# A change to a kernel

A Trainium2 kernel in raw Bass for eight cores. Each change is traced through the code before it is run; then its result is given, and at the end why.

## The inputs

From the reference program:

~~~python
kernel_name = 'mk_adj_preln_d4_adj_r2_ec4d1a'
~~~

The reference program's inputs, by name, type and shape, before any split over the cores:

~~~text
x: float32 [8, 1024, 128]
adj: int32 [8, 1024, 1024]
nodemask: float32 [8, 1024]
L0_gnn_weight: float32 [3, 128, 128]
L0_gnn_w_ih: float32 [384, 128]
L0_gnn_w_hh: float32 [384, 128]
L0_gnn_b_ih: float32 [384]
L0_gnn_b_hh: float32 [384]
L1_gnn_Wq: float32 [128, 128]
L1_gnn_Wk: float32 [128, 128]
L1_gnn_Wv: float32 [128, 128]
L1_gnn_Wo: float32 [128, 128]
L1_gnn_bo: float32 [128]
L2_gnn_W: float32 [128, 128]
L2_gnn_a: float32 [256, 1]
L3_gnn_W: float32 [128, 128]
L3_gnn_a: float32 [256, 1]
~~~

## The kernel

This version passes the check below. Parts that the changes do not touch are left out, as marked.

~~~python
from contextlib import ExitStack
from itertools import zip_longest
import concourse.bass as bass
from concourse import mybir
F32, BF16, F16, I32 = mybir.dt.float32, mybir.dt.bfloat16, mybir.dt.float16, mybir.dt.int32
ACT = mybir.ActivationFunctionType
ALU = mybir.AluOpType
P = 128
G, N, D = 8, 1024, 128
T = N // P
HALF = N // 2
TH = T // 2
LAYERS = 3
HEADS, HD = 8, 16
PAIRS = HEADS // 2
SLOT = 32
PARTS = 3
Q_BLOCKS = (0, 0, 1)
K_BLOCKS = (1, 0, 0)
ROWS = HD * len(Q_BLOCKS)
TOPS = 2
GROUP = P // 2
REST = HD * 2 * (PAIRS - 1)
# ... lines 24 to 26 left out
LAG = T // 2
UNIT_STEPS = T * PAIRS + LAG
AHEAD = 3
SLOPE = 0.2
EPS = 1e-5
NO_EDGE = -float(2 ** 100)
# ... lines 33 to 45 left out
PROBS = 16
OW = 132
GRU_COLS = {"ident": P, "wih_t": 3 * D, "w0_t": LAYERS * D, "whh_t": 3 * D, "bih": 3, "bhh": 3}
LATE_COLS = {"gat_wt": 2 * D, "gat_a": 4, "gat_arep": 4 * P, "wq": P + REST, "wk": P + REST, "wv": D, "wo": D,
             "wo_last": 2 * D, "bo": D, "slot_sum": P, "row_parts": 3}
def columns_of(tile, widths):
    at = 0
# ... lines 53 to 55 left out
def build(nc, x, adj, adj_t, nodemask, gru_pack, late_pack, gat_w, out):
    with ExitStack() as ctx:
        def sb(name, shape, dt=F32):
            return ctx.enter_context(nc.sbuf_tensor(name, shape, dt))
# ... lines 60 to 63 left out
        ident_s, wih_s, w0t_s, whh_s, bih_s, bhh_s = columns_of(gru_s, GRU_COLS)
        w0t_s = w0t_s.rearrange("p (l d) -> p l d", l=LAYERS)
        gwt_s, ga_s, garep_s, wq_s, wk_s, wv_s, wo_s, wo_last_s, bo_s, slotsum_s, rowparts_s = columns_of(late_s, LATE_COLS)
# ... lines 67 to 74 left out
        identb_s = sb("identb_s", [P, P], BF16)
        minus_s = sb("minus_s", [PARTS, P], BF16)
        alone_col = sb("alone_col", [P, T], BF16)
        alone_row = sb("alone_row", [1, N], BF16)
        top_parts = sb("top_parts", [P, T, PARTS], BF16)
        top_row = sb("top_row", [PARTS, N], BF16)
        mask_s = sb("mask_s", [P, T])
# ... lines 82 to 87 stand in the diff
        top_units = sb("top_units", [TOPS, N], F16)
        rowsq = sb("rowsq", [P, 2])
        bound = sb("bound", [P, 2])
        grow = sb("grow", [P, 2])
        product = sb("product", [P, 1])
        shrink = sb("shrink", [P, 1])
        hsum = sb("hsum", [P, 2])
        vsum = sb("vsum", [1, HEADS, HD])
        vrest = sb("vrest", [1, HEADS, HD])
        vparts = sb("vparts", [1, PARTS, HEADS, SLOT], BF16)
        vsum_rows = sb("vsum_rows", [PARTS, HEADS, SLOT], BF16)
        edge01 = sb("edge01", [P, T, N], F16)
        noedge = sb("noedge", [P, T, N], BF16)
        noedge_t = sb("noedge_t", [P, T, N], BF16)
        stage = sb("stage", [P, STAGES, N], I32)
        xs = sb("xs", [P, T, D])
        xn = sb("xn", [P, T, D])
        hT = sb("hT", [P, N])
        stats = sb("stats", [P, T, 6])
        mv = sb("mv", [P, T, 2])
        rstd = sb("rstd", [P, T])
        var = sb("var", [P, T])
        minus_half = sb("minus_half", [P, T])
        h_parts = sb("h_parts", [P, 2, N], F16)
        work = sb("work", [P, PROBS, HALF])
        q_rows = sb("q_rows", [P, PAIRS, N], F16)
        k_rows = sb("k_rows", [P, PAIRS, N], F16)
        qp = sb("qp", [P, 2, N], F16)
        kp = sb("kp", [P, 2, N], F16)
        vp = sb("vp", [P, T, HEADS, SLOT])
        rowmax = sb("rowmax", [P, PAIRS, 2 * T])
# ... lines 119 to 123 left out
        first_hi = stage[:, 5, :].bitcast(F16).rearrange("p (i n) -> p i n", i=4)
# ... lines 125 to 131 left out
        psum = ctx.enter_context(nc.psum_tensor("banks", [P, 8, HALF], F32))
        halves = (slice(0, HALF), slice(HALF, N))
        quarters = (slice(0, HALF // 2), slice(HALF // 2, HALF))
        def two_banks(k):
            return psum[:, k:k + 2, :].rearrange("p a b -> p (a b)")
        workn = work[:, :, :].rearrange("p (a b) n -> p a (b n)", b=2)
# ... lines 138 to 144 left out
        f1row = qp[:, :, :].rearrange("p a n -> p (a n)").bitcast(F32)
        qmask_s, kmask_s, kunit_s = (rowparts_s[:, i:i + 1] for i in range(3))
        w_rows = {0: wq_s, 1: wk_s}
        gy, gp = work[:, 0:YBUFS, :], work[:, YBUFS:YBUFS + GBUFS, :]
        gup, gexp = work[:, 12:14, :], work[:, 14:16, :]
# ... lines 150 to 153 left out
        last_sums, spread = 7, (4, 5, 6, 7)
        def score_bank(u):
            return (4, 7)[u % 2] if u < T else (4, 7, 5, 6)[u % 4]
        def sums(k, half):
            b = (bank_b, bank_a)[half][k][0]
            return psum[:, b:b + 2, 0:2 * OW].rearrange("p b (t c) -> p b t c", c=OW)
# ... lines 160 to 166 stand in the diff
                 "hs_ready hnat_ready hi_ready lo_ready agg_ready aggT_ready hn_ready r_ready "
# ... lines 168 to 174 stand in the diff
                 "gpv_step gout_ready elu_out result_ready mask_in divided ctx_in rcp_ready spread_ready last_divided wo_ready gfold_ready").split()
        S = {n: sem(n) for n in names}
        stage_in = [sem(f"stage_in{k}") for k in range(STAGES)]
        stage_used = [sem(f"stage_used{k}") for k in range(STAGES)]
        max_in = [sem(f"max_in{u}") for u in range(UNITS)]
        def row_uses(unit):
            hp, half = divmod(unit, 2)
            return [("row", unit, hp, half * TH + i, a) for i in range(TH) for a in range(2)]
        lead_uses = row_uses(0) + [("max", 0)] + row_uses(1)[:AHEAD]
        step_uses = row_uses(1)[AHEAD:]
        for unit in range(2, UNITS):
            rows = row_uses(unit)
            step_uses += rows[:1] + [("max", unit - 1)] + rows[1:]
        step_uses += [("max", UNITS - 1)] + [("sum", hp) for hp in range(PAIRS - 1)]
        slot_order = lead_uses + step_uses + [("sum", PAIRS - 1), ("wo",)]
        slot_at = {u: n for n, u in enumerate(slot_order)}
        def slot_bank(n):
            return 2 * (n % 2)
        def streams(step):
            at = [(half, *divmod(step - half * LAG, T)) for half in range(2)]
            return [(half, hp, kt) for half, hp, kt in at if step >= half * LAG and hp < PAIRS]
        jobs = [(step, half, hp, kt, a) for step in range(UNIT_STEPS) for a in (0, 1) for half, hp, kt in streams(step)]
# ... lines 197 to 203 stand in the diff
        ROW_LOADS = 2 * (len(Q_BLOCKS) + len(K_BLOCKS))
        def rows_of(eng, keys, part):
            blocks, src, dst = ((Q_BLOCKS, qp, q_rows), (K_BLOCKS, kp, k_rows))[keys]
            eng.wait_ge(S[("part1_ready", "part2_ready")[part]], 2 * (keys + 1))
            for n, p in enumerate(blocks):
                if p == part:
                    for a in range(2):
                        eng.dma_start(dst[a * GROUP + n * HD:a * GROUP + (n + 1) * HD, 1:PAIRS, :],
                                      src[a * REST // 2:(a + 1) * REST // 2, part, :]).then_inc(S["rows_in"], 16)
        @block.sync
        def _(sp):
            sp.dma_start(xs[:, :, :], x).then_inc(x_in, 16)
            for dst, src in gru_loads:
                sp.dma_start(dst, src).then_inc(gru_in, 16)
            for n in range(2 * T):
                k, t = n % STAGES, n % T
                if n == T:
                    for dst, src in late_loads:
                        sp.dma_start(dst, src).then_inc(late_in, 16)
                if n >= STAGES:
                    sp.wait_ge(stage_used[k], 1)
                sp.dma_start(stage[:, k, :], (adj, adj_t)[n // T][t * P:(t + 1) * P, :]).then_inc(stage_in[k], 16)
            sp.dma_start(mask_s[:, :], nodemask).then_inc(S["mask_in"], 16)
            sp.wait_ge(filled_s, FILLS)
            for a in range(2):
                for hp in range(1, PAIRS):
                    sp.dma_start(k_rows[a * GROUP + ROWS:a * GROUP + ROWS + TOPS, hp, :], top_units[:, :]).then_inc(S["units_in"], 16)
            def contexts(hp):
                sp.wait_ge(S["divided"], hp + 1)
                for j in range(4):
                    row = (2 * hp + j % 2) * HD
                    sp.dma_start(ctx_all[row:row + HD, halves[j // 2]], ctxn[SLOT * j:SLOT * j + HD, hp, :]).then_inc(S["ctx_in"], 16)
            def maxima_in(unit):
                hp, half = divmod(unit, 2)
                sp.wait_ge(S["maxrow_ready"], unit + 1)
                for a in range(2):
                    row = a * GROUP + ROWS
                    sp.dma_start(q_rows[row:row + TOPS, hp, halves[half]],
                                 maxrow[a * TOPS * TH:(a + 1) * TOPS * TH, unit % 2, :]).then_inc(max_in[unit], 16)
            for p in range(2):
                for keys in range(2):
                    rows_of(sp, keys, p)
            maxima_in(0)
            sp.wait_ge(S["vsum_cut"], PARTS + 1)
            sp.dma_start(vsum_rows[:, :, :], vparts[:, :, :, :]).then_inc(S["vsum_in"], 16)
# ... lines 249 to 252 left out
            for h in range(2):
                sp.wait_ge(S["result_ready"], h + 1)
                sp.dma_start(out[:, h * TH:(h + 1) * TH, :],
                             result[:, halves[h]].rearrange("p (t d) -> p t d", t=TH)).then_inc(stored, 16)
            sp.wait_ge(stored, 2 * 16)
        @block.gpsimd
        def _(pool):
# ... lines 260 to 266 left out
            pool.memset(qp[:, 0, 0:HALF], 1.0).then_inc(filled_s, 1)
            pool.memset(minus_half[:], -0.5).then_inc(filled_s, 1)
            pool.memset(vp[:, :, :, :], 0.0).then_inc(filled_s, 1)
            pool.wait_ge(filled_s, 3)
            pool.memset(vp[:, :, :, HD:HD + 1], 1.0).then_inc(filled_s, 1)
            pool.memset(wh[:, :, D:OW], 1.0).then_inc(filled_s, 1)
# ... lines 273 to 276 left out
            pool.memset(ones_b[:], 1.0).then_inc(filled_s, 1)
            pool.memset(all_but_one[:], 1.0 - N).then_inc(filled_s, 1)
# ... lines 279 to 282 left out
            pool.memset(vparts[:, 0, :, HD:HD + 1], float(N)).then_inc(filled_s, 1)
            pool.memset(hsum[:], 0.0).then_inc(filled_s, 1)
            pool.wait_ge(filled_s, FILLS)
            for n in range(T, 2 * T):
                k, t = n % STAGES, n % T
                pool.wait_ge(stage_in[k], 16 * (n // STAGES + 1))
                pool.tensor_scalar(noedge_t[:, t, :], stage[:, k, :], 0.0, NO_EDGE, ALU.is_le, ALU.mult
                                   ).then_inc(noedge_t_ready, 1)
# ... lines 291 to 295 left out
            pool.tensor_scalar(product[:], grow[:, 0:1], grow[:, 1:2], HD ** 0.5, ALU.mult, ALU.mult).then_inc(S["product_ready"], 1)
            deviations(0, 1)
            pool.wait_ge(S["vsum_saved"], 1)
            first, second, third = (vparts[:, p, :, 0:HD] for p in range(PARTS))
            pool.tensor_copy(first, vsum[:]).then_inc(S["vsum_cut"], 1)
            pool.wait_ge(S["vsum_cut"], 1)
            pool.tensor_tensor(vrest[:], vsum[:], first, ALU.subtract).then_inc(S["vsum_cut"], 1)
            pool.wait_ge(S["vsum_cut"], 2)
            pool.tensor_copy(second, vrest[:]).then_inc(S["vsum_cut"], 1)
            pool.wait_ge(S["vsum_cut"], 3)
            pool.tensor_tensor(third, vrest[:], second, ALU.subtract).then_inc(S["vsum_cut"], 1)
# ... lines 307 to 313 left out
        def _(dve):
# ... lines 315 to 330 left out
            def normalise_steps(h, summed=False):
# ... lines 332 to 350 left out
                for t in ts:
                    v.tensor_scalar(xn[:, t, :], xs[:, t, :], mv[:, t, 0:1], rstd[:, t:t + 1],
                                    ALU.subtract, ALU.mult).then_inc(S["norm_ready"], 1)
# ... lines 354 to 360 left out
            for h in range(2):
                dve.wait_ge(S["norm_ready"], TH * (h + 1))
                v.tensor_scalar(hs[:, halves[h]], flat(xn, h), 0.0, H_SCALE, ALU.max, ALU.mult).then_inc(S["hs_ready"], 1)
            dve.wait_ge(gru_in, 16 * len(gru_loads))
            v.tensor_tensor(brz_s[:], bih_s[:], bhh_s[:], ALU.add).then_inc(consts_ready, 1)
            dve.wait_ge(consts_ready, 1)
            v.tensor_scalar(nbz_s[:], brz_s[:, 1:2], -1.0, None, ALU.mult).then_inc(consts_ready, 1)
            for t in range(T):
                dve.wait_ge(stage_in[t], 16)
                v.tensor_scalar(edge01[:, t, :], stage[:, t, :], 0.0, None, ALU.not_equal).then_inc(edge_ready, 1)
                if t == 0:
                    for h in range(2):
                        dve.wait_ge(S["hi_ready"], h + 1)
                        v.tensor_tensor(h_lo[:, halves[h]], hs[:, halves[h]], h_hi[:, halves[h]], ALU.subtract
                                        ).then_inc(S["lo_ready"], 1)
            def no_edges(*ts):
                for t in ts:
                    v.tensor_scalar(noedge[:, t, :], stage[:, t, :], 0.0, NO_EDGE, ALU.is_le, ALU.mult
                                    ).then_inc(stage_used[t], 1)
            no_edges(*range(0, 4))
            v.tensor_copy(identb_s[:], ident_s[:]).then_inc(consts_ready, 1)
            v.tensor_copy(identh_s[:], ident_s[:]).then_inc(consts_ready, 1)
            v.tensor_scalar(minus_ident[:], ident_s[:], -1.0, None, ALU.mult).then_inc(consts_ready, 1)
            for l in range(LAYERS):
                for h in range(2):
                    c = halves[h]
                    if l:
# ... lines 388 to 400 stand in the diff
                    dve.wait_ge(S["hn_ready"], 2 * l + h + 1)
                    link(v.scalar_tensor_tensor(out=tT[:, c], in0=psum[:, h, :], scalar=bhh_s[:, 2:3], in1=rT[:, c],
                                                op0=ALU.add, op1=ALU.mult))
                    dve.wait_ge(S["n_ready"], 2 * l + h + 1)
                    v.tensor_tensor(tT[:, c], psum[:, 2 + h, :], tT[:, c], ALU.add).then_inc(S["t_ready"], 1)
                    dve.wait_ge(S["zT_ready"], 2 * l + h + 1)
                    link(v.tensor_tensor(zhT[:, c], zT[:, c], hT[:, c], ALU.mult))
                    dve.wait_ge(S["nT_ready"], 2 * l + h + 1)
                    dve.wait_ge(S["wT_ready"], 2 * l + h + 1)
                    link(v.tensor_tensor(tT[:, c], nT[:, c], wT[:, c], ALU.mult))
                    v.tensor_tensor(hT[:, c], tT[:, c], zhT[:, c], ALU.add).then_inc(S["h_ready"], 1)
            for h in range(2):
                dve.wait_ge(S["back_ready"], h + 1)
                link(v.tensor_tensor(flat(xs, h), psum[:, h, :], flat(xs, h), ALU.add))
            normalise(0, 1)
            for i, (keys, h, bank) in enumerate(FIRST_ROWS):
                dve.wait_ge(S["first_hi_ready"], i + 1)
                v.scalar_tensor_tensor(out=(q_rows, k_rows)[keys][:, 0, halves[h]], in0=first_hi[:, i, :], scalar=(qmask_s, kmask_s)[keys],
                                       in1=psum[:, bank, :], op0=ALU.mult, op1=ALU.add).then_inc(S["rows0_ready"], 1)
            for t in range(T):
                dve.wait_ge(stage_used[t], 1)
            def empty(use):
                n, kind = slot_at[use], use[0]
                bank = slot_bank(n)
                dve.wait_ge(S["slot_ready"], n + 1)
# ... lines 426 to 440 left out
                elif kind == "sum":
# ... lines 442 to 445 left out
                    v.tensor_tensor(ctxn[:, hp, :], pvs[:, hp, :], rl[:], ALU.mult).then_inc(S["slot_free"], 1)
                    dve.wait_ge(S["slot_free"], n + 1)
                    dve.sem_inc(S["divided"], 1)
            def last_contexts():
                n = slot_at[("sum", PAIRS - 1)]
                hp = PAIRS - 1
                dve.wait_ge(S["slot_ready"], n + 1)
# ... lines 453 to 455 left out
                def divide(i):
                    c = slice(i * P, (i + 1) * P)
                    dve.wait_ge(S["spread_ready"], i + 1)
                    v.tensor_tensor(ctxn[:, hp, c], pvs[:, hp, c], psum[:, spread[i], 0:P], ALU.mult).then_inc(S["last_divided"], 1)
# ... lines 460 to 471 left out
            def cut_maxima(unit):
                hp, half = divmod(unit, 2)
                tops = rowmax[:, hp, :].rearrange("p (a t) -> p a t", a=2)[:, :, half * TH:(half + 1) * TH]
                rest = maxrest[:, unit % 2, :].rearrange("p (a t) -> p a t", a=2)
# ... lines 476 to 479 left out
                v.scalar_tensor_tensor(out=parts[:, :, 1, :], in0=parts[:, :, 0, :], scalar=-TOP_UNIT, in1=rest,
                                       op0=ALU.mult, op1=ALU.add).then_inc(S["maxpart_ready"], 1)
            dve.wait_ge(noedge_t_ready, T)
# ... lines 483 to 497 left out
            for k in range(2):
# ... lines 499 to 501 left out
                def maxima(half):
                    c = slice(half * TH, (half + 1) * TH)
                    part = [top_parts[:, c, p] for p in range(PARTS)]
                    dve.wait_ge(S["rowmax_done"], k * T + (half + 1) * TH)
                    dve.wait_ge(S["fcol_saved"], WH_BANKS * (k + 1))
                    v.tensor_scalar(gm[:, c], mf2[:, c], SLOPE, None, ALU.mult).then_inc(S["small"], 1)
# ... lines 508 to 514 left out
                    v.tensor_tensor(part[2], gx[:, c], part[1], ALU.subtract).then_inc(S["top_ready"], 1)
# ... lines 516 to 564 left out
                for u in range(STEPS):
# ... lines 566 to 572 left out
                    elif u == T + 4:
                        for _ in range(3 if k == 0 else 2):
                            next(first_half, None)
                    elif u in (T + 5, T + 6):
                        next(first_half, None)
                for _ in first_half:
                    pass
                next_norm = normalise_steps(0) if k == 0 else iter(())
                for _ in range(NORM_FIRST):
                    next(next_norm, None)
                for _ in zip_longest(next_norm, epilogue_steps(1)):
                    pass
                if k == 0:
                    normalise(1)
        @block.scalar
        def _(act):
            a = nc.scalar
# ... lines 590 to 597 stand in the diff
            turn_in(0)
            act.wait_ge(wfold_psum, 1)
            for l in range(LAYERS):
                a.copy(wfold_s[:, l, :], psum[:, 4 + l, 0:3 * D]).then_inc(wfold_ready, 1)
            act.wait_ge(consts_ready, 2)
            for l in range(LAYERS):
                if l:
                    for h in range(2):
                        act.wait_ge(S["hnat_ready"], 2 * (l - 1) + h + 1)
                        a.activation(h_hi[:, halves[h]], psum[:, h, :], ACT.Copy, scale=H_SCALE).then_inc(S["hi_ready"], 1)
                for h in range(2):
                    c = halves[h]
                    act.wait_ge(S["agg_ready"], 2 * l + h + 1)
                    a.activation(aggT[:, c], psum[:, 2 + h, :], ACT.Copy, scale=1.0 / H_SCALE).then_inc(S["aggT_ready"], 1)
                    act.wait_ge(S["r_ready"], 2 * l + h + 1)
                    a.activation(rT[:, c], psum[:, 4 + h, :], ACT.Sigmoid, bias=brz_s[:, 0:1]).then_inc(S["rT_ready"], 1)
                    act.wait_ge(S["z_ready"], 2 * l + h + 1)
                    a.activation(zT[:, c], psum[:, 6 + h, :], ACT.Sigmoid, bias=brz_s[:, 1:2]).then_inc(S["zT_ready"], 1)
                    a.activation(wT[:, c], psum[:, 6 + h, :], ACT.Sigmoid, bias=nbz_s[:], scale=-1.0).then_inc(S["wT_ready"], 1)
                    act.wait_ge(S["t_ready"], 2 * l + h + 1)
                    a.activation(nT[:, c], tT[:, c], ACT.Tanh, bias=bih_s[:, 2:3]).then_inc(S["nT_ready"], 1)
            act.wait_ge(S["sumsq_psum"], 1)
            a.activation(bound[:], psum[:, 4, 0:2], ACT.Copy, scale=float(P * 2 ** -20)).then_inc(S["sumsq_saved"], 1)
            act.wait_ge(folded, 1)
            for k in range(2):
                a.activation(warep_s[:, k, 0, :], psum[:, 6 + k, 0:P], ACT.Copy, scale=1.0 - SLOPE).then_inc(S["gfold_ready"], 1)
                a.copy(warep_s[:, k, 1, :], psum[:, 6 + k, P:2 * P]).then_inc(S["gfold_ready"], 1)
                a.activation(gw_s[:, k, D:D + 2], psum[:, 6 + k, 2 * P:2 * P + 2], ACT.Copy, scale=1.0 - SLOPE
                             ).then_inc(S["gfold_ready"], 1)
                a.activation(gw_s[:, k, D + 2:D + 3], psum[:, 6 + k, 2 * P + 1:2 * P + 2], ACT.Copy, scale=SLOPE
                             ).then_inc(S["gfold_ready"], 1)
            act.wait_ge(S["grow_ready"], 1)
            for keys in range(2):
                a.activation(w_rows[keys], w_rows[keys], ACT.Copy, scale=grow[:, keys:keys + 1]).then_inc(S["weights_grown"], 1)
# ... lines 632 to 644 stand in the diff
                if keys:
# ... lines 646 to 659 stand in the diff
                act.wait_ge(S["pv_done"], hp * T + half * LAG + T)
                a.copy(pvs[rows, hp, :], psum[rows, 7, :]).then_inc(S["pair_saved"], 1)
            act.wait_ge(S["shrink_ready"], 1)
            for n, (step, half, hp, kt, _) in enumerate(jobs):
                act.wait_ge(S["score_ready"], n + 1)
                if n >= PROBS:
                    act.wait_ge(S["pv_done"], jobs[n - PROBS][0] + 1)
                a.activation(work[:, n % PROBS, :], psum[:, 4 + n % 3, :], ACT.Exp, scale=shrink[:]).then_inc(S["prob_ready"], 1)
                if step >= 2 and n == first_job[step] + 1:
                    for unit in unit_ends(step - 2):
# ... lines 670 to 672 left out
            a.copy(alone_row[:], psum[0:1, 7, :].bitcast(BF16)).then_inc(S["alone_saved"], 1)
            for k in range(2):
# ... lines 675 to 679 left out
                def columns(b):
                    act.wait_ge(S["wh_psum"], WH_BANKS * k + b + 1)
                    tiles, o = projected(b)
                    a.copy(fcol[:, tiles, :], o[:, :, D:WEXT]).then_inc(S["fcol_saved"], 1)
                def states(b):
                    tiles, o = projected(b)
                    a.copy(wh[:, tiles, 0:D], o[:, :, 0:D]).then_inc(S["wh_ready"], 1)
                for h in range(2):
                    act.wait_ge(S["f1_psum"], 2 * k + h + 1)
                    a.copy(f1row[:, halves[h]], psum[:, f1_bank[h], :]).then_inc(S["f1_ready"], 1)
# ... lines 690 to 729 left out
        def _(pe):
            mm = nc.tensor.matmul
# ... lines 732 to 749 left out
            def natural(l, h):
                pe.wait_ge(S["h_ready"], 2 * (l - 1) + h + 1)
                for t in range(TH):
                    last = nc.tensor.transpose(psum[:, h, t * P:(t + 1) * P],
                                               hT[:, (h * TH + t) * P:(h * TH + t + 1) * P], ident_s[:])
                return last
# ... lines 756 to 768 left out
            def input_gates(l, h):
                c = halves[h]
                pe.wait_ge(S["lo_ready"], 2 * l + h + 1)
                mm(psum[:, h, :], whh_s[:, 2 * D:3 * D], hT[:, c], start=True, stop=True).then_inc(S["hn_ready"], 1)
                pe.wait_ge(S["aggT_ready"], 2 * l + h + 1)
                mm(psum[:, 4 + h, :], wfold_s[:, l, 0:D], aggT[:, c], start=False, stop=True).then_inc(S["r_ready"], 1)
                mm(psum[:, 2 + h, :], wfold_s[:, l, 2 * D:3 * D], aggT[:, c], start=True, stop=True).then_inc(S["n_ready"], 1)
                mm(psum[:, 6 + h, :], wfold_s[:, l, D:2 * D], aggT[:, c], start=False, stop=True).then_inc(S["z_ready"], 1)
            for l in range(LAYERS):
                if l == 0:
                    pe.wait_ge(wfold_ready, LAYERS)
                    for h in range(2):
                        pe.wait_ge(S["hT_ready"], h + 1)
# ... lines 782 to 784 left out
                    rest = (T - 1,)
                else:
                    natural(l, 0).then_inc(S["hnat_ready"], 1)
                    state_gates(0)
                    aggregate(l, tiles_of(0), (0, 1))
                    natural(l, 1).then_inc(S["hnat_ready"], 1)
                    state_gates(1)
                    rest = tiles_of(1)
                for h in range(2):
                    aggregate(l, rest, (h,)).then_inc(S["agg_ready"], 1)
                    input_gates(l, h)
            pe.wait_ge(S["rT_ready"], 2 * (LAYERS - 1) + 1)
# ... lines 797 to 816 stand in the diff
                if before:
                    pe.wait_ge(S["slot_free"], before[-1] + 1)
            def row_half(use, h):
                _, unit, hp, t, a = use
                rows = slice(a * GROUP, a * GROUP + ROWS)
                return mm(psum[:, slot_bank(slot_at[use]) + h, :], q_rows[rows, hp, t * P:(t + 1) * P],
                          k_rows[rows, hp, halves[h]], start=True, stop=True)
            def fill(use):
                n, kind = slot_at[use], use[0]
                bank = slot_bank(n)
                slots_free(n)
                if kind == "row":
                    for h in range(2):
                        last = row_half(use, h)
                elif kind == "max":
                    pe.wait_ge(S["maxpart_ready"], use[1] + 1)
                    last = nc.tensor.transpose(psum[0:2 * TOPS * TH, bank, :].bitcast(F16)[:, 0:P],
                                               maxpart[:, use[1] % 2, :], identh_s[:])
                elif kind == "sum":
                    pe.wait_ge(S["pair_saved"], 2 * use[1] + 2)
                    last = mm(psum[:, bank, :], slotsum_s[:], pvs[:, use[1], :], start=True, stop=True)
                last.then_inc(S["slot_ready"], 1)
            def project():
                rows = (PAIRS - 1) * 2 * HD
                for use in slot_order[-2:]:
                    slots_free(slot_at[use])
                pe.wait_ge(S["ctx_in"], 16 * 4 * (PAIRS - 1))
                for t in range(T):
                    mm(psum[:, t % TH, t // TH * P:(t // TH + 1) * P], ctx_all[0:rows, t * P:(t + 1) * P], wo_s[0:rows, :],
                       start=(t < TH), stop=False, skip_group_check=True)
            def project_last():
                hp = PAIRS - 1
                pe.wait_ge(S["pair_saved"], UNITS)
                for i in range(TH):
                    last = mm(psum[:, last_sums, 4 * i:4 * (i + 1)], pvs[:, hp, i * P:(i + 1) * P], slotsum_s[:, 0:P:SLOT],
                              start=True, stop=True)
                last.then_inc(S["slot_ready"], 1)
                pe.wait_ge(S["rcp_ready"], 1)
                for i in range(TH):
                    mm(psum[:, spread[i], 0:P], rl[:, i * P:(i + 1) * P], ident_s[:],
                       start=True, stop=True).then_inc(S["spread_ready"], 1)
                for i in range(TH):
                    pe.wait_ge(S["last_divided"], i + 1)
                    for h in range(2):
# ... lines 861 to 877 stand in the diff
                mm(psum[:, 4 + n % 3, :], k_rows[rows, hp, kt * P:(kt + 1) * P], q_rows[rows, hp, halves[half]],
                   start=False, stop=True).then_inc(S["score_ready"], 1)
            def context(step):
                pe.wait_ge(S["prob_ready"], first_job[step + 1])
                if step == 0:
                    pe.wait_ge(S["vsum_in"], 16)
                ns = range(first_job[step], first_job[step + 1])
                for n in ns:
                    _, half, hp, kt, a = jobs[n]
                    if kt == 0:
                        if hp:
                            pe.wait_ge(S["pair_saved"], 2 * hp + half - 1)
                        j = 2 * half + a
                        mm(psum[SLOT * j:SLOT * (j + 1), 7, :], vsum_rows[:, 2 * hp + a, :], lone[:, halves[half]], start=True, stop=False)
                for n in ns:
                    _, half, hp, kt, a = jobs[n]
                    j = 2 * half + a
                    last = mm(psum[SLOT * j:SLOT * (j + 1), 7, :], vp[:, kt, 2 * hp + a, :], work[:, n % PROBS, :],
                              start=False, stop=(kt == T - 1))
                last.then_inc(S["pv_done"], 1)
            pe.wait_ge(S["weights_grown"], 2)
            for i, (keys, h, bank) in enumerate(FIRST_ROWS):
                pe.wait_ge(S["hT_ready"], 2 + h + 1)
# ... lines 901 to 932 stand in the diff
            todo = list(step_uses)
            for step in range(UNIT_STEPS):
                for half, hp, kt in streams(step):
                    if kt == 0:
                        pe.wait_ge(max_in[2 * hp + half], 16 * 2)
                ns = list(range(first_job[step], first_job[step + 1]))
                for turn in range(2):
                    rows = []
                    while todo and not rows:
                        if todo[0][0] == "sum" and step < T * todo[0][1] + LAG + T + 2:
                            break
                        use = todo.pop(0)
                        if use[0] == "row":
                            rows.append(use)
                        else:
                            fill(use)
                            if use[0] == "sum":
# ... lines 950 to 970 stand in the diff
                    project()
            context(UNIT_STEPS - 1)
            project_last()
            pe.wait_ge(S["alone_ready"], 1)
            for t in range(T):
                last = nc.tensor.transpose(psum[0:1, 7, :].bitcast(BF16)[:, t * P:(t + 1) * P], alone_col[:, t:t + 1], identb_s[:])
            last.then_inc(S["alone_psum"], 1)
            keep_warm(WARM_NORM, 4)
            for k in range(2):
                a_banks = bank_a[k]
                def less_rows(bank, rows):
                    return mm(psum[:, bank, :], minus_s[0:rows.shape[0], :], rows, start=False, stop=True, skip_group_check=True)
                def columns_of(f, bank, h):
                    return mm(psum[:, bank, :], warep_s[:, k, f, :], hT[:, halves[h]], start=True, stop=(f == 1), skip_group_check=True)
                def f2_of(h):
                    pe.wait_ge(S["hT_ready"], 2 * (2 + k) + h + 1)
                    columns_of(1, f2_bank[h], h).then_inc(S["f2_ready"], 1)
                def f1_of(h):
                    pe.wait_ge(S["alone_saved"], 1)
                    columns_of(0, f1_bank[h], h)
                    less_rows(f1_bank[h], alone_row[:, halves[h]]).then_inc(S["f1_psum"], 1)
# ... lines 992 to 1013 left out
                def gat_scores(u):
# ... lines 1015 to 1027 left out
                    less_rows(b, top_row[:, halves[half]]).then_inc(S["gscore_ready"], 1)
# ... lines 1029 to 1057 left out
def kernel(x, adj, nodemask, L0_gnn_weight, L0_gnn_w_ih, L0_gnn_w_hh, L0_gnn_b_ih, L0_gnn_b_hh,
# ... lines 1059 to 1062 left out
    def by_row(w):
# ... lines 1064 to 1066 left out
        rest = pairs[:, 1:].transpose(0, 2, 3, 1)
# ... lines 1068 to 1082 left out
    row = np.arange(P)
# ... lines 1084 to 1107 left out
        for core in range(G):
# ... lines 1109 to 1115 left out
~~~

## The check

Each version is built for the chip and then run in the instruction-level simulator with its race detector on. The run must end, and the outputs must be finite and agree with the reference within bounds. A version can fail by a data race, a semaphore race, a deadlock, NaN or inf, wrong values, a read of memory that it has not written, or a refusal by the build. The simulator fills memory that was never written with NaN and refuses most reads of bytes that still belong to an earlier tile.

## Change 1, to the kernel above

~~~diff
--- before.py
+++ after.py
@@ -82,6 +82,7 @@
         ones_s = sb("ones_s", [P, P])
         identh_s = sb("identh_s", [P, P], F16)
         minus_ident = sb("minus_ident", [P, P], F16)
+        minus_lows = sb("minus_lows", [P, P], F16)
         ones_b = sb("ones_b", [P, PARTS], BF16)
         all_but_one = sb("all_but_one", [PARTS, 1])
         lone = sb("lone", [PARTS, N], BF16)
@@ -160,7 +161,7 @@
         gru_in, late_in = sem("gru_in"), sem("late_in")
         consts_ready, filled_s, folded, wfold_psum, wfold_ready = (
             sem(n) for n in ("consts_ready", "filled", "folded", "wfold_psum", "wfold_ready"))
-        CONSTS, FILLS = 5, 14
+        CONSTS, FILLS = 6, 14
         edge_ready, noedge_t_ready = sem("edge_ready"), sem("noedge_t_ready")
         x_in, stored = sem("x_in"), sem("stored")
         names = ("chain var_ready rstd_ready norm_ready turned hT_ready "
@@ -168,7 +169,7 @@
                  "n_ready z_ready rT_ready zT_ready wT_ready t_ready nT_ready h_ready back_ready "
                  "rowsq_ready sumsq_psum sumsq_saved bounded grow_ready product_ready shrink_ready weights_grown units_in "
                  "first_ready first_hi_ready rows0_ready proj_ready part1_ready rest_ready part2_ready rows_in maxpart_ready maxrow_ready rowmax_done "
-                 "lone_psum lone_ready vsum_psum vsum_saved vsum_cut vsum_in "
+                 "later_low later_rows hsum_ready lone_psum lone_ready vsum_psum vsum_saved vsum_cut vsum_in "
                  "slot_ready slot_free v_psum v_ready score_ready prob_ready pv_done pair_saved "
                  "wh_psum wh_ready f2_ready f1_psum f1_ready fcol_saved alone_ready alone_psum alone_saved "
                  "small less_one top_ready top_psum toprow_ready gscore_ready relu_ready arg_ready gprob_ready "
@@ -197,7 +198,9 @@
         first_job = [sum(1 for j in jobs if j[0] < step) for step in range(UNIT_STEPS + 1)]
         def unit_ends(step):
             return [2 * hp + half for half, hp, kt in streams(step) if kt == T - 1]
-        FIRST_ROWS = ((0, 0, 0), (1, 0, 2), (1, 1, 1), (0, 1, 3))
+        FIRST_ROWS = ((0, 0, 0), (1, 0, 2), (1, 1, 1))
+        LATER_ROWS = 4
+        rest_bank = ((5, 6), (7, 4))
         block = ctx.enter_context(nc.Block())
         gru_loads = [(gru_s[:], gru_pack)]
         late_loads = [(late_s[:], late_pack), (gw_s[:, :, 0:D], gat_w)]
@@ -388,13 +391,13 @@
                         dve.wait_ge(S["hi_ready"], 2 * l + h + 1)
                         v.scalar_tensor_tensor(out=h_lo[:, c], in0=psum[:, h, :], scalar=H_SCALE, in1=h_hi[:, c],
                                                op0=ALU.mult, op1=ALU.subtract).then_inc(S["lo_ready"], 1)
-                if l:
-                    no_edges(*range(2 + 2 * l, 4 + 2 * l))
                 if l == 1:
+                    no_edges(*range(4, T))
                     dve.wait_ge(late_in, 16 * len(late_loads))
                     for keys in range(2):
                         v.tensor_tensor_reduce(squares[:, keys, :], w_rows[keys], w_rows[keys], 1.0, 0.0, ALU.mult, ALU.add,
                                                rowsq[:, keys:keys + 1]).then_inc(S["rowsq_ready"], 1)
+                    v.tensor_scalar(minus_lows[:], ident_s[:], qmask_s, None, ALU.mult).then_inc(consts_ready, 1)
                 for h in range(2):
                     c = halves[h]
                     dve.wait_ge(S["rT_ready"], 2 * l + h + 1)
@@ -590,8 +593,7 @@
             def turn_in(k, banks=(0, 1), hs=(0, 1)):
                 for h in hs:
                     act.wait_ge(S["turned"], 2 * k + h + 1)
-                    a.activation(hT[:, h * HALF:(h + 1) * HALF], psum[:, banks[h], :], ACT.Relu,
-                                 accum_out=hsum[:, h:h + 1] if k == 1 else None).then_inc(S["hT_ready"], 1)
+                    a.activation(hT[:, h * HALF:(h + 1) * HALF], psum[:, banks[h], :], ACT.Relu).then_inc(S["hT_ready"], 1)
             for h in range(2):
                 act.wait_ge(S["hs_ready"], h + 1)
                 a.copy(h_hi[:, halves[h]], hs[:, halves[h]]).then_inc(S["hi_ready"], 1)
@@ -632,13 +634,13 @@
             act.wait_ge(filled_s, FILLS)
             for h in range(2):
                 act.wait_ge(S["lone_psum"], h + 1)
-                a.activation(lone[:, halves[h]], psum[0:PARTS, 4 + h, :], ACT.Relu, scale=1.0 / NO_EDGE, bias=all_but_one[:]
+                a.activation(lone[:, halves[h]], psum[0:PARTS, 5 - h, :], ACT.Relu, scale=1.0 / NO_EDGE, bias=all_but_one[:]
                              ).then_inc(S["lone_ready"], 1)
             turn_in(1)
             def part(keys, h, p):
                 out = (qp, kp)[keys][0:REST, p, halves[h]]
                 act.wait_ge(S[("proj_ready", "rest_ready")[p]], 2 * keys + h + 1)
-                a.copy(out, psum[0:REST, 4 + 2 * keys + h, :]).then_inc(S[("part1_ready", "part2_ready")[p]], 1)
+                a.copy(out, psum[0:REST, rest_bank[keys][h], :]).then_inc(S[("part1_ready", "part2_ready")[p]], 1)
             act.wait_ge(noedge_t_ready, T)
             for i, (keys, h, bank) in enumerate(FIRST_ROWS):
                 act.wait_ge(S["first_ready"], i + 1)
@@ -646,14 +648,23 @@
                     a.activation(first_hi[:, i, :], psum[:, bank, :], ACT.Identity, bias=kunit_s).then_inc(S["first_hi_ready"], 1)
                 else:
                     a.copy(first_hi[:, i, :], psum[:, bank, :]).then_inc(S["first_hi_ready"], 1)
-            for p in range(2):
-                for keys in range(2):
-                    for h in range(2):
-                        part(keys, h, p)
+            n = len(FIRST_ROWS)
+            act.wait_ge(S["first_ready"], n + 1)
+            a.copy(first_hi[:, n, :], psum[:, LATER_ROWS, :]).then_inc(S["first_hi_ready"], 1)
+            act.wait_ge(S["later_low"], 1)
+            a.copy(q_rows[:, 0, halves[1]], psum[:, LATER_ROWS, :]).then_inc(S["later_rows"], 1)
+            for keys in range(2):
+                for h in range(2):
+                    part(keys, h, 0)
+            for h in range(2):
+                a.activation(workn[:, h, 0:HALF], hT[:, halves[h]], ACT.Copy, accum_out=hsum[:, h:h + 1]).then_inc(S["hsum_ready"], 1)
+            for keys in range(2):
+                for h in range(2):
+                    part(keys, h, 1)
             act.wait_ge(S["v_psum"], 2)
-            a.copy(vp[:, :, :, 0:HD], two_banks(4).rearrange("p (t h d) -> p t h d", t=T, h=HEADS)).then_inc(S["v_ready"], 1)
+            a.copy(vp[:, :, :, 0:HD], two_banks(5).rearrange("p (t h d) -> p t h d", t=T, h=HEADS)).then_inc(S["v_ready"], 1)
             act.wait_ge(S["vsum_psum"], 1)
-            a.copy(vsum[:], psum[0:1, 6, 0:D].rearrange("p (h d) -> p h d", h=HEADS)).then_inc(S["vsum_saved"], 1)
+            a.copy(vsum[:], psum[0:1, 7, 0:D].rearrange("p (h d) -> p h d", h=HEADS)).then_inc(S["vsum_saved"], 1)
             def save(unit):
                 hp, half = divmod(unit, 2)
                 rows = slice(half * GROUP, (half + 1) * GROUP)
@@ -797,20 +808,22 @@
             pe.wait_ge(S["rowsq_ready"], 2)
             pe.wait_ge(filled_s, FILLS)
             mm(psum[:, 4, 0:2], ones_s[:], rowsq[:], start=True, stop=True).then_inc(S["sumsq_psum"], 1)
-            for h in range(2):
-                natural(LAYERS, h).then_inc(S["back_ready"], 1)
+            def lone_rows(h):
+                for t in range(T):
+                    pe.wait_ge(noedge_t_ready, t + 1)
+                    last = mm(psum[0:PARTS, 5 - h, :], ones_b[:], noedge_t[:, t, halves[h]], start=(t == 0), stop=(t == T - 1))
+                last.then_inc(S["lone_psum"], 1)
+            natural(LAYERS, 0).then_inc(S["back_ready"], 1)
+            pe.wait_ge(S["rT_ready"], 2 * LAYERS)
+            lone_rows(0)
+            natural(LAYERS, 1).then_inc(S["back_ready"], 1)
             pe.wait_ge(late_in, 16 * len(late_loads))
             for k in range(2):
                 mm(psum[:, 6 + k, 0:2 * P], gwt_s[:, k, :], garep_s[:, k, :, :].rearrange("p c n -> p (c n)"), start=True, stop=True)
                 last = mm(psum[:, 6 + k, 2 * P:2 * P + 2], gwt_s[:, k, :], ga_s[:, k, :], start=True, stop=True)
             last.then_inc(folded, 1)
             pe.wait_ge(S["sumsq_saved"], 1)
-            pe.wait_ge(S["rT_ready"], 2 * LAYERS)
-            pe.wait_ge(noedge_t_ready, T)
-            for h in range(2):
-                for t in range(T):
-                    last = mm(psum[0:PARTS, 4 + h, :], ones_b[:], noedge_t[:, t, halves[h]], start=(t == 0), stop=(t == T - 1))
-                last.then_inc(S["lone_psum"], 1)
+            lone_rows(1)
             turn_out(1)
             def slots_free(n):
                 before = [m for m in range(n) if slot_bank(m) == slot_bank(n)]
@@ -861,17 +874,22 @@
                         last = mm(psum[:, i, h * P:(h + 1) * P], ctxn[:, hp, i * P:(i + 1) * P], wo_last_s[:, h, :],
                                   start=False, stop=True, skip_group_check=True)
                     last.then_inc(S["wo_ready"], 1)
-            def values():
-                for h in range(2):
-                    for t in range(TH):
-                        last = mm(psum[:, 4 + h, t * P:(t + 1) * P], hT[:, (h * TH + t) * P:(h * TH + t + 1) * P],
-                                  wv_s[:], start=True, stop=True)
-                    last.then_inc(S["v_psum"], 1)
-            def mask(n):
+            def values(h):
+                pe.wait_ge(S["part2_ready"], 2)
+                for t in range(TH):
+                    last = mm(psum[:, 5 + h, t * P:(t + 1) * P], hT[:, (h * TH + t) * P:(h * TH + t + 1) * P],
+                              wv_s[:], start=True, stop=True)
+                last.then_inc(S["v_psum"], 1)
+            def mask(n, rows, start):
                 _, half, hp, kt, a = jobs[n]
+                rows = slice(rows * GROUP, (rows + 1) * GROUP)
+                mm(psum[:, 4 + n % 3, :], identb_s[rows, :], noedge_t[rows, kt, halves[half]], start=start, stop=False)
+            def own_mask(n):
                 if n >= 3:
                     pe.wait_ge(S["prob_ready"], n - 2)
-                mm(psum[:, 4 + n % 3, :], identb_s[:], noedge_t[:, kt, halves[half]], start=True, stop=False)
+                mask(n, jobs[n][4], True)
+            def other_mask(n):
+                mask(n, 1 - jobs[n][4], False)
             def score(n):
                 _, half, hp, kt, a = jobs[n]
                 rows = slice(a * GROUP, a * GROUP + ROWS + TOPS)
@@ -901,32 +919,56 @@
                 mm(psum[:, bank, :], w_rows[keys][:, 0:P], hT[:, halves[h]], start=True, stop=True).then_inc(S["first_ready"], 1)
             pe.wait_ge(S["lone_ready"], 2)
             pe.wait_ge(S["gfold_ready"], 2 * 4)
-            for keys in range(2):
+            mm(psum[:, LATER_ROWS, :], w_rows[0][:, 0:P], hT[:, halves[1]], start=True, stop=False, skip_group_check=True
+               ).then_inc(S["first_ready"], 1)
+            pe.wait_ge(consts_ready, CONSTS)
+            def later_low():
+                n = len(FIRST_ROWS)
+                pe.wait_ge(S["first_hi_ready"], n + 1)
+                mm(psum[:, LATER_ROWS, :], minus_lows[:], first_hi[:, n, :], start=False, stop=True, skip_group_check=True
+                   ).then_inc(S["later_low"], 1)
+            def project_rest(keys, h):
+                if (keys, h) == (1, 1):
+                    pe.wait_ge(S["later_rows"], 1)
+                mm(psum[0:REST, rest_bank[keys][h], :], w_rows[keys][:, P:P + REST], hT[:, halves[h]], start=True, stop=False,
+                   skip_group_check=True).then_inc(S["proj_ready"], 1)
+            def rest_low(keys):
                 for h in range(2):
-                    mm(psum[0:REST, 4 + 2 * keys + h, :], w_rows[keys][:, P:P + REST], hT[:, halves[h]], start=True, stop=False,
-                       skip_group_check=True).then_inc(S["proj_ready"], 1)
-            pe.wait_ge(consts_ready, CONSTS)
-            pe.wait_ge(S["rows0_ready"], 3)
-            def rest(keys, h):
-                pe.wait_ge(S["part1_ready"], 2 * keys + h + 1)
-                mm(psum[0:REST, 4 + 2 * keys + h, :], minus_ident[0:REST, 0:REST], (qp, kp)[keys][0:REST, 0, halves[h]],
-                   start=False, stop=True, skip_group_check=True).then_inc(S["rest_ready"], 1)
+                    pe.wait_ge(S["part1_ready"], 2 * keys + h + 1)
+                    mm(psum[0:REST, rest_bank[keys][h], :], minus_ident[0:REST, 0:REST], (qp, kp)[keys][0:REST, 0, halves[h]],
+                       start=False, stop=True, skip_group_check=True).then_inc(S["rest_ready"], 1)
             def value_sums():
                 pe.wait_ge(S["part2_ready"], 3)
+                pe.wait_ge(S["hsum_ready"], 2)
                 for h in range(2):
-                    last = mm(psum[0:1, 6, 0:D], hsum[:, h:h + 1], wv_s[:], start=(h == 0), stop=(h == 1))
+                    last = mm(psum[0:1, 7, 0:D], hsum[:, h:h + 1], wv_s[:], start=(h == 0), stop=(h == 1))
                 last.then_inc(S["vsum_psum"], 1)
-            def all_values():
-                pe.wait_ge(S["part2_ready"], 2)
-                values()
-            between = {1: lambda: rest(0, 0), 2: lambda: rest(0, 1), 3: lambda: rest(1, 0), 4: lambda: rest(1, 1),
-                       6: all_values, 7: value_sums}
-            for i, use in enumerate(lead_uses):
-                if i == 1:
-                    pe.wait_ge(S["rows0_ready"], 4)
-                fill(use)
-                if i in between:
-                    between[i]()
+            rows = iter(lead_uses)
+            def next_row():
+                fill(next(rows))
+            pe.wait_ge(S["rows0_ready"], len(FIRST_ROWS))
+            next_row()
+            next_row()
+            later_low()
+            project_rest(0, 0)
+            next_row()
+            project_rest(0, 1)
+            next_row()
+            project_rest(1, 0)
+            next_row()
+            project_rest(1, 1)
+            next_row()
+            rest_low(0)
+            next_row()
+            next_row()
+            rest_low(1)
+            next_row()
+            next_row()
+            values(0)
+            next_row()
+            values(1)
+            next_row()
+            value_sums()
             pe.wait_ge(S["v_ready"], 1)
             pe.wait_ge(S["vsum_saved"], 1)
             keep_warm(WARM_SCORES, 7)
@@ -950,21 +992,23 @@
                                 break
                     a = 1 - rows[0][4] if rows else turn
                     now = [n for n in ns if jobs[n][4] == a]
-                    order_now = now
-                    for n in order_now:
-                        mask(n)
+                    if rows and rows[0] == row_uses(2)[0]:
+                        pe.wait_ge(S["rows_in"], 16 * ROW_LOADS)
+                        pe.wait_ge(S["units_in"], 16 * 2 * (PAIRS - 1))
+                    own_mask(now[0])
                     if rows:
-                        if rows[0] == row_uses(2)[0]:
-                            pe.wait_ge(S["rows_in"], 16 * ROW_LOADS)
-                            pe.wait_ge(S["units_in"], 16 * 2 * (PAIRS - 1))
                         slots_free(slot_at[rows[0]])
-                    for h in range(2):
-                        if rows:
-                            last = row_half(rows[0], h)
-                        if h < len(order_now):
-                            score(order_now[h])
+                        row_half(rows[0], 0)
+                    if len(now) > 1:
+                        own_mask(now[1])
+                        other_mask(now[0])
+                        score(now[0])
+                        other_mask(now[1])
+                    else:
+                        other_mask(now[0])
+                    score(now[-1])
                     if rows:
-                        last.then_inc(S["slot_ready"], 1)
+                        row_half(rows[0], 1).then_inc(S["slot_ready"], 1)
                 if step:
                     context(step - 1)
                 if step == UNIT_STEPS - 1:
~~~

### Trace

1. Hunks in order.
 - `minus_lows` [128,128] F16 is added, 256 bytes per partition. CONSTS goes from 5 to 6.
 - Three semaphores are added: `later_low`, `later_rows`, `hsum_ready`.
 - FIRST_ROWS shrinks to three. LATER_ROWS is bank 4, and rest_bank is ((5,6),(7,4)).
 - DVE: tiles 4..7 of `no_edges` all run at l == 1, and `minus_lows` is written there.
 - ACT: `accum_out` leaves turn_in(1). Lone reads bank `5 - h`. The later-row copies and the hsum copies into `workn` are new. v is read from banks 5 and 6, vsum from bank 7.
 - PE: `lone_rows` is split around `natural(LAYERS, 1)`. The lead order is rewritten, and the mask becomes two 64-row matmuls.

2. Constants. The `consts_ready` increments are brz 1, nbz 2, identb 3, identh 4, minus_ident 5, minus_lows 6, all on DVE. PE's `wait_ge(consts_ready, CONSTS)` therefore sees the sixth. `minus_lows` reads `ident_s` (after gru_in) and `qmask_s` (after `dve.wait_ge(late_in, ...)`, just above it). A [P,1] scalar on VectorE is legal. The growth is small and the SBUF total cannot be formed from the printed lines.

3. Does running `no_edges(4..7)` at l == 1 starve anything? The SP queue issues the late loads at n == 8, before its stage_used waits. At l == 1 DVE signals stage_used before it waits on late_in. Pool then gets every adj_t tile. There is no cycle, and tiles 6 and 7 are freed earlier than before.

4. lone_rows(0) goes to bank 5. That bank's last user is the r gate of l=2, h=1, which ACT reads into rT as its sixth increment; `pe.wait_ge(S["rT_ready"], 2 * LAYERS)` stands before the matmuls. Can PE block here while Pool needs PE? noedge_t needs stage_in, stage_used and FILLS, and PE has already waited for FILLS. DVE waits for back_ready 2 meanwhile, but its stage_used increments came at l ≤ 1. lone_rows(1) goes to bank 4 after `sumsq_saved`. The fold into banks 6 and 7 still follows natural(LAYERS, 1), whose h_ready 6 implies wT was read. ACT reads `5 - h`, so bank 5 then 4, matching the lone_psum order.

5. Later rows. PE waits lone_ready 2 and gfold_ready 8, then writes bank 4 (first_ready 4). ACT waits first_ready n + 1 = 4 and copies to first_hi[:, 3, :], inside the four-part view; ACT has already waited for noedge_t_ready 8, so stage 5 is free. PE waits first_hi_ready 4 and adds minus_lows.T @ hi, the diagonal qmask times hi, which is what DVE's `op0=mult, op1=add` gave. ACT waits later_low and writes q_rows[:, 0, half 1]. Bank 4 is next written by project_rest(1,1), behind `wait_ge(S["later_rows"], 1)`.

6. Is q half 1 read before it exists? lead_uses has 8 rows of unit 0, one max and 3 rows of unit 1, 12 in all. The next_row calls are 2+1+1+1+1+2+2+1+1 = 12. The first unit-1 row is the tenth call; the later_rows wait stands before the sixth. Unit 0 needs q half 0 and both k halves, exactly the three rows0_ready increments. maxima_in(1) follows DVE results of unit-1 rows, so its DMA into rows 48 and 49 comes after ACT's copy.

7. Remaining lead banks.
 - (0,0) uses 5, after lone_ready. (0,1) and (1,0) use 6 and 7, after gfold_ready 8.
 - rest_low waits part1_ready 1..4 in turn. ACT finishes all part 0 copies without needing rest_low, so no cycle forms.
 - values(h) writes 5 and 6 after part2_ready 2; ACT reads two_banks(5).
 - value_sums writes 7 after part2_ready 3, the (1,0) copy.
 - Bank 4 next gets own_mask(0). ACT's last read there is part(1,1,1), which precedes the v copy on ACT's strict FIFO (the Trainium skill, PSUM page), and PE waits v_ready and vsum_saved first.

8. hsum. `workn[:, h, 0:HALF]` is work buffer 2h. hT was written by ACT itself; does anything order that read? PE's first matmuls wait hT_ready 4 and ACT waits first_ready, so the order passes through semaphores. The first exps overwrite work 0 and 2 after hsum_ready → value_sums → vsum_psum → ACT. Aliases of work in lines 138 to 144 are not printed. The visible GRU users of scratch are finished, because turned 4 follows the normalisation. ACT Copy with an accumulator output is an ordinary activation form, and Pool zeroed hsum under FILLS.

9. Split masks, values. identb_s[rows, :] with 64 rows and M=128 writes all 128 outputs; own_mask with start=True puts zeros in the other half, and other_mask adds the rest. The sum is the old mask. Step 0: now = [0], giving own 0, row half, other 0, score 0. Step 4: two jobs, giving own n0, row half 0, own n1, other n0, score n0, other n1, score n1, row half 1. For n1 = n0+1, own_mask waits prob_ready n1-2, i.e. job n1-3, whose score came earlier. The row alternation is untouched: the lead ends on a=0 and step_uses begins with a=1, so a=0 jobs go first. Nothing stalls, and slot_ready goes on the last half.

10. Split masks, row tiles. In step 0 other_mask(0) uses rows 64..127 and score(0) uses rows 0..49, back to back into bank 4. The old mask covered all 128 rows, so this pairing is new. The Trainium skill (PSUM page) warns that two writes from different row tiles into one bank and quadrant can collide on silicon. It also states that matmuls start and complete in program order and that writes land in issue order, which is the order the values need; it does not say they avoid overlap. In the two-job case each adjacent pair starting at own n0 targets distinct banks (own n0 with row half, own n1 with other n0, score n0 with other n1), but a small overlap remains possible. Whether the simulator counts two accesses of one in-order queue as a conflict is not shown by any printed line. This stays open.

11. Weighing. Every buffer, bank and semaphore move closes, and no cycle or wrong value appears. The riskiest new access is other_mask followed by score in one bank from opposite row halves; as data it is ordered by TensorE's program order, and the chain continues through `score_ready`. If anything fails, that bank conflict would be met first. The forecast is a pass, with that reservation.

Verdict before the run: it passes the check (chance of passing: 64 in 100).

### Result

The version failed with a data race.

~~~text
PsumBankConflict: PSUM bank conflict (core 0): PE WRITE(banks) and the earlier PE WRITE(banks) both use PSUM bank 4, partitions 0-31, and nothing orders them: the earlier instruction is PE instruction #272 and engine PE is only synchronized with PE instructions through #263. PSUM collision: two Tensor Engine matmuls from different row tiles (stationary operands at SBUF partitions 0 and 64, tiling mode 64x128) write the same PSUM bank quadrant (partitions 0-127 and 0-127) without ordering. The PE array runs different row tiles of one tiling mode concurrently; on trn2 this is NRT error 1004 (PSUM_COLLISION) at 4 or more fp32 columns per matmul and silently wrong sums at 1-2 columns.
Prior Instruction I-2221 :  PE Matmult wait:S[max_in0]>=32 out=[dt.float32@banks_set+2048:[[4096, 128], [1, 512]]] in=[dt.bfloat16@noedge_t_set:[[8192, 64], [1, 512]], dt.bfloat16@identb_s_set:[[128, 64], [1, 128]]] start_tensor_calc=True stop_tensor_calc=False tile_size=(64, 128) tile_position=(0, 0) 
Current Instruction I-2224 :  PE Matmult out=[dt.float32@banks_set+2048:[[4096, 128], [1, 512]]] in=[dt.bfloat16@noedge_t_set+524288:[[8192, 64], [1, 512]], dt.bfloat16@identb_s_set+8192:[[128, 64], [1, 128]]] start_tensor_calc=False stop_tensor_calc=False tile_size=(64, 128) tile_position=(64, 0) 
~~~

## Trying a fix

The message names two 64x128 matmuls of job 0 into bank 4: I-2221 is `own_mask(now[0])`, operands at partition 0, tile position (0, 0); I-2224 is `other_mask(now[0])`, operands at partition 64, position (64, 0). Only `row_half(rows[0], 0)` stands between them, and it carries no wait that orders the two. Step 10 found the hazard, but named `other_mask` with `score`, which has it too. The split in `mask(n, rows, start)` set both off; queue order does not keep row tiles apart. A repair must order both crossings or remove them. Semaphore waits would need up to two per job. One mask matmul over all 128 rows, as in the passing kernel, removes both pairs; the new interleave with `row_half` can stay. The other printed accumulations use 128 rows or were there before.

~~~diff
--- before.py
+++ after.py
@@ -881,14 +881,9 @@
                               wv_s[:], start=True, stop=True)
                 last.then_inc(S["v_psum"], 1)
-            def mask(n, rows, start):
+            def mask(n):
                 _, half, hp, kt, a = jobs[n]
-                rows = slice(rows * GROUP, (rows + 1) * GROUP)
-                mm(psum[:, 4 + n % 3, :], identb_s[rows, :], noedge_t[rows, kt, halves[half]], start=start, stop=False)
-            def own_mask(n):
                 if n >= 3:
                     pe.wait_ge(S["prob_ready"], n - 2)
-                mask(n, jobs[n][4], True)
-            def other_mask(n):
-                mask(n, 1 - jobs[n][4], False)
+                mm(psum[:, 4 + n % 3, :], identb_s[:], noedge_t[:, kt, halves[half]], start=True, stop=False)
             def score(n):
                 _, half, hp, kt, a = jobs[n]
@@ -996,15 +991,11 @@
                         pe.wait_ge(S["rows_in"], 16 * ROW_LOADS)
                         pe.wait_ge(S["units_in"], 16 * 2 * (PAIRS - 1))
-                    own_mask(now[0])
+                    mask(now[0])
                     if rows:
                         slots_free(slot_at[rows[0]])
                         row_half(rows[0], 0)
                     if len(now) > 1:
-                        own_mask(now[1])
-                        other_mask(now[0])
+                        mask(now[1])
                         score(now[0])
-                        other_mask(now[1])
-                    else:
-                        other_mask(now[0])
                     score(now[-1])
                     if rows:
~~~

Each score bank now gets one 128-row mask and one score, the same pair of tiling modes as in the kernel that passed. The row halves stay in banks 0 to 3, so their row tile never meets a score's in one bank. The second mask waits for the probability of job n - 3, whose score was issued earlier, so no cycle forms. The remaining risk is a later fault that the early stop hid, such as in the moved sums or bank reuse; the traced orders there close. Chance of passing: 88 in 100.

The patched version passed the check.

The check confirms that the patched version is free of the reported conflict, though it was not run on a chip. The patch cures the fault by removing the row-tile pair, and adds no wait. It gives up the 64-row masks and any overlap of a mask's row tile with `row_half`. The later rows, the new sums and the moved banks stay; no run tested them alone. No other printed place needs the same mend.

## Why change 1 failed

The rule is on the Trainium skill's PSUM page: TensorE writes from different row tiles of one tiling mode must not meet in one bank and quadrant, and software must order them. Before the change each mask used all 128 rows, so a score bank got no two writes from opposite 64-row tiles without a wait between them.

A run on a chip could fail: the page measures error 1004 from 4 columns, and here there are 512.

The trace in hindsight. Step 10 went wrong. It reached the hazard and quoted the warning, then set against it that "matmuls start and complete in program order". As step 10 itself granted, that does not exclude overlap: the Trainium skill's TensorE page has row tiles starting about 4 ns apart. What the simulator reports was indeed not printed, but the warning outweighed program order, so the forecast of a pass was wrong. Step 11 was also wrong that the access is "as data" ordered by TensorE's program order: two row tiles of one mode can write together, and the message gives error 1004 at this width and silently wrong sums at 1-2 columns. Its sentence that the conflict of `other_mask` with score would be met first was wrong too: the pair of `own_mask` and `other_mask` was met first.

Step 10 named `other_mask(0)` with `score(0)`, which breaks the same rule as the reported pair, but it missed the reported pair itself, `own_mask(0)` with `other_mask(0)`. In the patched version a score still follows a mask in its bank, but that mask is a full-row matmul.

Step 10's two-job claim is incomplete as well. The pairs it lists do use distinct banks, but they are only every second adjacent pair: in own n0, row half 0, own n1, other n0, score n0, other n1, score n1, each `other_mask` is directly followed by a score in the same bank from the opposite row half. Listing bank and row tile per matmul would have shown it.

To carry over. When matmuls from different row tiles write one PSUM bank, for example after a full-row matmul is split into row halves, list row tile, tile size, bank and quadrants for each matmul. Program order on TensorE does not keep two row tiles of one mode from writing together.
